# A change to a kernel

A Trainium2 kernel in raw Bass. Each change is traced through the code before it is run; then its result is given, and at the end why.

## The inputs

From the reference program:

~~~python
kernel_name = 'mk_gnn_resnorm_d4_gnn_r8_50d453'
~~~

The reference program's inputs, by name, type and shape:

~~~text
x: float32 [6250, 128]
src: int32 [206250]
dst: int32 [206250]
edge_attr_128: float32 [206250, 128]
edge_type_8: int32 [206250]
L0_gnn_W_emb: float32 [128, 128]
L0_gnn_b_emb: float32 [128]
L0_gnn_bases: float32 [2, 4, 128, 128]
L0_gnn_w_coe: float32 [2, 8, 4]
L0_gnn_self_loop: float32 [2, 128, 128]
L0_gnn_bn_gamma: float32 [2, 128]
L0_gnn_bn_beta: float32 [2, 128]
L0_gnn_bn_mean: float32 [2, 128]
L0_gnn_bn_var: float32 [2, 128]
L2_gnn_W_msg: float32 [128, 128]
L2_gnn_attn_w: float32 [256]
L2_gnn_W_res: float32 [128, 128]
L2_gnn_passthrough_coef: float32 [1]
~~~

## The kernel

This version passes the check below. Parts that the changes do not touch are left out, as marked.

~~~python
from contextlib import ExitStack
import concourse.bass as bass
from concourse import mybir
ALU = mybir.AluOpType
ACT = mybir.ActivationFunctionType
AX = mybir.AxisListType
F32 = mybir.dt.float32
F16 = mybir.dt.float16
BF16 = mybir.dt.bfloat16
I32 = mybir.dt.int32
P = 128
D = 128
NODES, EDGES = 6250, 206250
RELATIONS, BASES, LAYERS = 8, 4, 2
BN_EPS, LN_EPS, LEAKY = 1e-3, 1e-5, 0.01
NT = -(-NODES // P)
# ... lines 17 to 23 left out
REAL_CHUNKS = -(-EDGES // CHUNK)
PAD_DST = 8192
GROUPS, PER = 7, 5
SLOTS = GROUPS * PER
TILE_STEP = SLOTS * P // CHUNK
WIN = 8
# ... lines 30 to 33 left out
QUARTERS, QW, QCOLS = 4, 32, 10
QUADS = QUARTERS * QCOLS
QCHUNKS = QCOLS * P // CHUNK
NQ = NT * QUARTERS
QGROUPS = 2
QPG = NQ // QGROUPS
CELLS = NT + 2
OWN, LEFT = NT, NT + 1
BANK = 512 // QW
BLOCKS = [(b * BANK, min(BANK, NT - b * BANK)) for b in range(-(-NT // BANK))]
BATCH = 4
BATCHES = [range(b, min(b + BATCH, CELLS)) for b in range(0, CELLS, BATCH)]
LASTB = len(BATCHES) - 1
SPIECE = 10
SPIECES = (NT + 1) // SPIECE
REC = 5
TW = RELATIONS * D
GW = 2 * D + RELATIONS
# ... lines 52 to 54 left out
NSEG = NT // SEG
# ... lines 56 to 64 left out
assert (NT + 1) % SPIECE == 0 and LEFT in BATCHES[LASTB] and OWN in BATCHES[LASTB]
# ... lines 66 to 95 left out
def build(nc, ins, out):
# ... lines 97 to 106 left out
    k.table_d = [dram(f"table_{l}", (NPAD * RELATIONS, D)) for l in range(LAYERS)]
# ... lines 108 to 113 left out
    with ExitStack() as ctx:
# ... lines 115 to 117 left out
        both = sb("state_and_spare", [P, 2 * NPAD + NT])
# ... lines 119 to 132 left out
        with ExitStack() as layers:
            inner = lambda name, shape, dt=F32: layers.enter_context(nc.sbuf_tensor(name, shape, dt))
            k.rank8 = inner("rank8", [P, RELATIONS])
            k.iota8 = inner("iota8", [P, RELATIONS])
# ... lines 137 to 139 left out
            k.wr = inner("relation_weights", [P, LAYERS, TW])
# ... lines 141 to 143 left out
            k.norm = inner("norm", [P, NT])
# ... lines 145 to 147 left out
            with ExitStack() as sorted_:
# ... lines 149 to 151 left out
                k.count16 = narrow("count16", [P, NT * QW], F16)
# ... lines 153 to 176 left out
def phase_prepare(nc, k):
    with ExitStack() as ctx:
# ... lines 179 to 198 left out
        wt = sb("wt", [NT, QUARTERS])
        wl = sb("wl", [NT, QUARTERS], I32)
        wlf = sb("wlf", [NT, QUARTERS])
# ... lines 202 to 205 left out
        tiles = sb("tiles", [NT, 3], I32)
        tri = sb("earlier", [P, P])
# ... lines 208 to 213 left out
        coe = sb("coe", [P, LAYERS * RELATIONS * BASES])
# ... lines 215 to 235 left out
        def _(e):
# ... lines 237 to 252 left out
            e.dma_start(wt[:, :], k.wspan_d.rearrange("(t q) -> t q", q=QUARTERS)).then_inc(spans_in, 16)
            e.dma_start(wl[:, :], k.wlo_d.rearrange("(t q) -> t q", q=QUARTERS)).then_inc(spans_in, 16)
# ... lines 255 to 264 left out
        def _(e):
# ... lines 266 to 269 left out
            e.iota(lob[:, :], [[QW * QPG, QGROUPS]], base=0, channel_multiplier=QW,
                   allow_small_or_imprecise_dtypes=True).then_inc(consts, 1)
            e.iota(hib[:, :], [[QW * QPG, QGROUPS]], base=QW - 1, channel_multiplier=QW,
# ... lines 273 to 281 left out
            e.iota(k.iota8[:, :], [[1, RELATIONS]], base=0, channel_multiplier=0,
                   allow_small_or_imprecise_dtypes=True).then_inc(consts, 1)
            e.iota(k.rank8[:, :], [[1, RELATIONS]], base=1, channel_multiplier=0,
# ... lines 285 to 290 left out
            e.iota(k.count16[:, :], [[1, NT * QW]], base=0, channel_multiplier=0,
# ... lines 292 to 294 left out
            e.iota(k.tile32[:, :], [[QW, NT]], base=0, channel_multiplier=0,
# ... lines 296 to 303 left out
        def _(e):
            for t, ap in ((wemb[:, :], a["L0_gnn_W_emb"]),
# ... lines 306 to 309 left out
                          *((bn[i][:, :, :], a["L0_gnn_bn_" + n].rearrange("l f -> (l f)").partition_broadcast(P)
                             .rearrange("p (l f) -> p l f", l=LAYERS))
                            for i, n in enumerate(("gamma", "beta", "mean", "var")))):
# ... lines 313 to 316 left out
            with e.Fori(0, NSEG) as tb:
# ... lines 318 to 320 left out
                for i in range(SEG):
# ... lines 322 to 325 left out
                    e.activation(tsb[:, slot, :], pt[:, bass.ds(t & 1, 1), :].rearrange("p a c -> p (a c)"), ACT.Copy)
                    e.activation(k.self_[:, bass.ds(t, 1), :], pse[:, bass.ds(t & 1, 1), 0:D], ACT.Copy)
                    e.drain().then_inc(t_bank, 1)
                    e.wait_ge(t_bank, t + 3)
                    e.dma_start(k.table_d[0][bass.ds(t * (P * RELATIONS), P * RELATIONS), :]
                                .rearrange("(p r) f -> p (r f)", r=RELATIONS), tsb[:, slot, :]).then_inc(t_out[slot], 16)
# ... lines 332 to 334 left out
        def _(e):
# ... lines 336 to 338 left out
            with e.Fori(0, NSEG) as tb:
# ... lines 340 to 346 left out
                for i in range(SEG):
                    t = tb * SEG + i
                    e.wait_ge(t_bank, t + 1)
                    for h in range(2):
                        e.matmul(pt[:, bass.ds(t & 1, 1), h * 512:(h + 1) * 512], ht[:, i * P:(i + 1) * P],
                                 k.wr[:, 0, h * 512:(h + 1) * 512], start=True, stop=True)
# ... lines 353 to 355 left out
        def _(e):
            e.wait_ge(weights_in, 9 * 16)
            for b in range(BASES):
                for l in range(LAYERS):
                    for r in range(RELATIONS):
                        w = k.wr[:, l, r * D:(r + 1) * D]
                        c = coe[:, (l * RELATIONS + r) * BASES + b:(l * RELATIONS + r) * BASES + b + 1]
# ... lines 363 to 372 left out
            for m, op in enumerate((ALU.min, ALU.max)):
# ... lines 374 to 417 left out
            e.tensor_tensor(tsp[:, :], wlf[:, QUARTERS - 1:], wt[:, QUARTERS - 1:], ALU.add)
# ... lines 419 to 445 left out
def phase_first(nc, k):
    with ExitStack() as ctx:
        sb = lambda name, shape, dt=F32: ctx.enter_context(nc.sbuf_tensor(f"f_{name}", shape, dt))
        pb = lambda name, shape, dt=F32: ctx.enter_context(nc.psum_tensor(f"f_{name}", shape, dt))
# ... lines 450 to 453 left out
        rows = sb("rows", [P, SLOTS, GW])
        hot = sb("hot", [P, SLOTS, P])
        near = sb("near", [P, SLOTS])
        agg = sb("agg", [P, GW])
        small = sb("small", [P, 4, RELATIONS])
# ... lines 459 to 470 left out
        earlier = sb("earlier_hits", [P, QUADS, NT], F16)
        put_row = sb("put_row", [P, QUADS, 3, QW], F16)
        spare16 = k.x.rearrange("p t f -> p (t f)").bitcast(F16)
        mine = spare16[:, 0:NPAD].rearrange("p (j d) -> p j d", d=P)
        at = NPAD
        shot = spare16[:, at:at + 2 * BANK * P].rearrange("p (s j c) -> p s j c", s=2, c=P)
# ... lines 477 to 485 left out
        dhot = sb("dhot", [P, NT, QW], F16)
        xhot = sb("xhot", [P, 2, NT * QW], F16)
# ... lines 488 to 492 left out
        acc = pb("acc", [P, 512])
        pm = pb("pm", [P, 512])
        count_up = cells(pb("count_up", [P, 512])[:, :], False)
        eighths = count_up.rearrange("p (j e) -> p j e", e=RELATIONS)[:, :, 0]
        sort = pb("sort", [P, 512])
        kk = pm[:, :].bitcast(F16)[:, 0:3 * P].rearrange("p (x c) -> p x c", x=3)
        cnt = pb("cnt", [P, QUARTERS, 512])
# ... lines 500 to 513 left out
        def _(e):
            with e.Fori(0, NT) as t:
                for u in range(QUARTERS):
                    c = e.value_load(k.wlo[0:1, bass.ds(t * QUARTERS + u, 1)], min_val=0, max_val=REAL_CHUNKS)
# ... lines 518 to 522 left out
                for g in range(GROUPS):
# ... lines 524 to 529 left out
                    e.dma_start(rows[:, s, D:2 * D],
# ... lines 531 to 533 left out
        def _(e):
            with e.Fori(0, NT) as t:
                for g in range(GROUPS):
# ... lines 537 to 539 left out
                    for j in range(g * PER, (g + 1) * PER):
                        e.indirect_dma_start(
                            out=rows[:, j, 0:D], out_offset=None, in_=k.table_d[0],
# ... lines 543 to 545 left out
        def _(e):
# ... lines 547 to 550 left out
            def rank_quarter(t, u):
                e.wait_ge(cells_made, t + 1)
                e.wait_ge(rank_used, t * QUARTERS + u)
# ... lines 554 to 571 left out
            def place(t):
                e.wait_ge(puts_made, t + 1)
                e.wait_ge(t_sb, t)
                for u in range(QUARTERS):
                    for c in range(QCOLS):
                        a = u * QCOLS + c
                        m = e.matmul(pm[0:CELLS + 1, u * 3 * QW:(u + 1) * 3 * QW], put_col[:, a, :],
                                     put_row[:, a, :, :].rearrange("p x r -> p (x r)"), start=c == 0, stop=c == QCOLS - 1)
                m.then_inc(placed, 1)
            def count(t, b):
                lo, n = BLOCKS[b]
                e.wait_ge(shot_made, t * (len(BLOCKS) + 1) + (b + 2))
                e.wait_ge(cnt_moved, (t * len(BLOCKS) + b) * QUARTERS)
                for i in range(2):
                    for u in range(QUARTERS):
                        q = slice(u * QW, (u + 1) * QW)
                        e.matmul(cnt[:, u, 0:n * QW], shotx[q, i, :], xhot[q, i, lo * QW:(lo + n) * QW],
                                 start=i == 0, stop=False)
                for j in range(n):
                    for u in range(QUARTERS):
                        q = slice(u * QW, (u + 1) * QW)
                        m = e.matmul(cnt[:, u, j * QW:(j + 1) * QW], shot[q, b % 2, j, :], dhot[q, lo + j, :],
# ... lines 594 to 607 left out
            def tile(t, first):
                for g in range(GROUPS):
                    e.wait_ge(gathered[g], (t + 1) * (16 * PER))
                    e.wait_ge(hot_made, t * GROUPS + (g + 1))
                    e.wait_ge(attr_in[g], (t + 1) * 16)
                    if g == 0:
                        e.wait_ge(acc_free, t)
                    for j in range(g * PER, (g + 1) * PER):
                        m = e.matmul(acc[:, 0:GW], hot[:, j, :], rows[:, j, :], start=j == 0, stop=j == SLOTS - 1)
                    m.then_inc(ring, 1)
                    if g == 0 and not first:
                        place(t - 1)
                    if g < QUARTERS:
                        rank_quarter(t, g)
                    if g == QUARTERS:
                        rank_left(t)
                    if not first:
                        if g == 0:
                            turn_keys(t - 1)
                        if g == 1:
                            turn_h(t - 1)
                        if g == 2:
                            self_terms(t - 1)
                        if 2 <= g < 2 + len(BLOCKS):
                            count(t - 1, g - 2)
            tile(0, True)
            with e.Fori(1, NT) as t:
# ... lines 635 to 649 left out
        def _(e):
# ... lines 651 to 653 left out
            with e.Fori(0, NT) as t:
                e.wait_ge(placed, t + 1)
                e.wait_ge(srow_out, t * 16)
                e.activation(key_t[0:CELLS + 1, :, :].rearrange("c x (u r) -> c u x r", r=QW),
                             pm[0:CELLS + 1, 0:QUARTERS * 3 * QW].rearrange("c (u x r) -> c u x r", u=QUARTERS, x=3),
                             ACT.Copy).then_inc(key_moved, 1)
# ... lines 660 to 667 left out
                e.activation(ht[:, :], pm[:, 0:P], ACT.Copy).then_inc(ht_sb, 1)
                e.wait_ge(t_ps, t + 1)
                e.activation(k.self_[:, bass.ds(t, 1), :], pm[:, P:2 * P], ACT.Copy).then_inc(t_sb, 1)
                e.wait_ge(acc_free, t + 1)
                e.dma_start(k.attr_d[:, bass.ds(t * P, P)], agg[:, D:2 * D]).then_inc(attr_out, 16)
                e.wait_ge(stored, t * 16)
                for b, (lo, n) in enumerate(BLOCKS):
                    e.wait_ge(counted, t * len(BLOCKS) + (b + 3))
                    for u in range(QUARTERS):
                        e.activation(mine[:, lo:lo + n, u * QW:(u + 1) * QW],
                                     cnt[:, u, 0:n * QW].rearrange("p (j d) -> p j d", d=QW), ACT.Copy).then_inc(cnt_moved, 1)
                e.wait_ge(cnt_moved, (t + 1) * (len(BLOCKS) * QUARTERS))
# ... lines 680 to 685 left out
        def _(e):
            quads = lambda ap: ap.rearrange("p (u c) -> p u c", c=QCOLS)
            def hits(t):
                e.wait_ge(wrec_in, (t + 1) * (16 * QUARTERS))
                e.tensor_tensor(quads(dl[:, :]), quads(wrec[:, :, 0]),
                                spread(k.wbase[:, bass.ds(t, 1), :].rearrange("p a (u v) -> p (a u) v", u=QUARTERS)[:, :, 0],
# ... lines 692 to 695 left out
                e.scalar_tensor_tensor(target[:, :], wrec[:, :, 3], float(QW), dl[:, :], ALU.mult, ALU.add)
                e.drain()
                e.scalar_tensor_tensor(inw[:, :], dl[:, :], float(QW), inw[:, :], ALU.is_lt, ALU.mult)
# ... lines 699 to 706 left out
            def hits_before(t, u):
                e.wait_ge(ranked, t * QUARTERS + (u + 1))
# ... lines 709 to 711 left out
            def find_left(t):
# ... lines 713 to 716 left out
                e.tensor_scalar(over[:, :], rank[:, :], float(QW), None, ALU.is_ge)
                e.scalar_tensor_tensor(second[:, :], rank[:, :], 2.0 * QW, own[:, :], ALU.is_lt, ALU.mult)
                e.drain()
                e.tensor_tensor(second[:, :], second[:, :], over[:, :], ALU.mult)
                e.tensor_scalar(jump[:, :], jk[:, :], -1.0, 8.0 * OWN, ALU.mult, ALU.add)
# ... lines 722 to 726 left out
            def columns(t):
                e.wait_ge(placed, t)
                e.scalar_tensor_tensor(slot_row[:, :], second[:, :], -float(QW), rank[:, :], ALU.mult, ALU.add)
# ... lines 730 to 737 left out
            def rows_of_slots(t):
# ... lines 739 to 747 left out
                e.tensor_tensor(put_row[:, :, 0, :], repeat(count_up[:, 0:QW], QUADS), spread(slot_row[:, :], QW), ALU.is_equal)
                e.drain()
                e.tensor_tensor(put_row[:, :, 1, :], put_row[:, :, 0, :], spread(source[:, :], QW), ALU.mult)
                e.tensor_tensor(put_row[:, :, 2, :], put_row[:, :, 0, :], spread(target[:, :], QW), ALU.mult)
                e.drain().then_inc(puts_made, 1)
            def take(t):
                e.wait_ge(ring, t * GROUPS + 2 * GROUPS)
                e.wait_ge(attr_out, t * 16)
                e.tensor_copy(agg[:, :], acc[:, 0:GW])
                e.drain().then_inc(acc_free, 1)
            def close(t):
                norm = k.norm[:, bass.ds(t, 1)]
                count = agg[:, 2 * D:]
# ... lines 761 to 771 left out
                e.reduce_sum(norm, small[:, 2, :], AX.X)
                e.drain()
                e.wait_ge(ht_ps, t)
                e.scalar_tensor_tensor(h[:, :], agg[:, 0:D], norm, k.self_[:, bass.ds(t, 1), :].rearrange("p a f -> p (a f)"),
# ... lines 776 to 785 left out
            def keys(t):
                e.wait_ge(key_out, (t + 1) * 2)
                e.tensor_copy(kdi[:, :], key[:, 2, 0:CELLS])
                e.scalar_tensor_tensor(lrow[:, :], key[:, 0, CELLS:], float(P), key[:, 1, LEFT:LEFT + 1], ALU.mult, ALU.add)
                e.drain()
                e.tensor_scalar(kdi[:, :], kdi[:, :], QW - 1, None, ALU.bitwise_and)
# ... lines 792 to 796 left out
                e.tensor_tensor(extra[:, 0:1], kd[:, OWN:OWN + 1], k.tile32[:, bass.ds(t, 1)], ALU.add)
                e.scalar_tensor_tensor(extra[:, 1:2], key[:, 0, CELLS:], float(QW), kd[:, LEFT:LEFT + 1], ALU.mult, ALU.add)
                e.drain()
                e.wait_ge(counted, t * len(BLOCKS) + 2)
                e.tensor_tensor(dhot[:, :, :], repeat(count_up[:, 0:QW], NT), spread(kd[:, 0:NT], QW), ALU.is_equal)
                for i in range(2):
                    e.tensor_scalar(xhot[:, i, :], k.count16[:, :], extra[:, i:i + 1], None, ALU.is_equal)
                e.tensor_tensor(shotx[:, :, :], repeat(count_up[:, 0:P], 2), spread(key[:, 1, OWN:LEFT + 1], P), ALU.is_equal)\
                 .then_inc(shot_made, 1)
            def sources(t, b):
                if b < len(BLOCKS):
                    lo, n = BLOCKS[b]
                    e.wait_ge(counted, t * len(BLOCKS) + (b + 1))
                    e.tensor_tensor(shot[:, b % 2, 0:n, :], repeat(count_up[:, 0:P], n), spread(key[:, 1, lo:lo + n], P),
# ... lines 811 to 815 left out
            def tile(t, first):
                if not first:
                    take(t - 1)
                hits(t)
                base = k.tbase[:, bass.ds(t, 1)]
                for g in range(GROUPS):
                    e.wait_ge(rec_in[g], (t + 1) * 16)
                    e.wait_ge(ring, t * GROUPS + (g + 1))
                    s = slice(g * PER, (g + 1) * PER)
                    e.tensor_scalar(near[:, s], recs[:, s, 0], base, None, ALU.add)
                    e.drain()
                    e.tensor_tensor(hot[:, s, :], repeat(count_up[:, 0:P], PER), spread(near[:, s], P), ALU.is_equal)
                    e.tensor_tensor(rows[:, s, 2 * D:], repeat(k.iota8[:, :], PER),
                                    spread(recs[:, s, 3], RELATIONS), ALU.is_equal).then_inc(hot_made, 1)
                    if g == 0 and not first:
                        close(t - 1)
                    if 1 <= g <= QUARTERS:
                        hits_before(t, g - 1)
                    if not first:
                        if g == 1:
                            keys(t - 1)
                        if 1 <= g <= len(BLOCKS):
                            sources(t - 1, g - 1)
                    if g == QUARTERS:
                        find_left(t)
                    if g == QUARTERS + 1:
                        columns(t)
                rows_of_slots(t)
            tile(0, True)
            with e.Fori(1, NT) as t:
# ... lines 846 to 862 left out
            e.tensor_scalar(lastv[:, 0:1], lastv[:, 0:1], float(QW), 2.0 * NARROW_SPAN, ALU.is_ge, ALU.mult)
# ... lines 864 to 867 left out
            e.tensor_copy(k.most[:, :], lastv[:, 2:3])
            e.wait_ge(scale_ps, 1)
            e.tensor_copy(k.scale[:, 1:2], pm[:, 0:1])
            e.drain()
            e.reciprocal(k.scale[:, 0:1], k.scale[:, 1:2])
def phase_second(nc, k):
    with ExitStack() as ctx:
        sb = lambda name, shape, dt=F32: ctx.enter_context(nc.sbuf_tensor(f"g_{name}", shape, dt))
        pb = lambda name, shape, dt=F32: ctx.enter_context(nc.psum_tensor(f"g_{name}", shape, dt))
        def sem(name):
            k.sems.append(nc.alloc_semaphore(name="g_" + name))
            return k.sems[-1]
        hl = sb("hl", [P, NT, 2 * D], F16)
        rest = sb("rest", [P, SEG, D])
        srow = sb("srow", [P, SPIECES, SPIECE * P], F16)
        shot = sb("shot", [P, SPIECES, SPIECE * P], F16)
        OSLOTS, GSLOTS = 5, 3
        ohot = sb("ohot", [P, OSLOTS, BATCH, RELATIONS * QW], F16)
        grow = sb("grow", [P, GSLOTS, BATCH, 2 * D], F16)
        oslot = lambda b: OSLOTS - 1 if b == LASTB else b % (OSLOTS - 1)
        gslot = lambda b: GSLOTS - 1 if b == LASTB else b % (GSLOTS - 1)
        zsb = sb("zsb", [P, RELATIONS, P])
        lcur = sb("lcur", [P, 1], I32)
        h = sb("h", [P, D])
        pen = sb("pen", [P, NSEG, SW], BF16)
# ... lines 893 to 900 stand in the diff
        srow_in = [sem(f"srow_in{i}") for i in range(SPIECES)]
        cs_in = [sem(f"cs_in{g}") for g in range(NSEG)]
        stored = [sem(f"stored{g}") for g in range(NSEG)]
        s_made, g_ps, g_sb, o_made, scattered = sem("s_made"), sem("g_ps"), sem("g_sb"), sem("o_made"), sem("scattered")
        z_sb, agg_ps, agg_free = sem("z_sb"), sem("agg_ps"), sem("agg_free")
        idx_made, left_in = sem("idx_made"), sem("left_in")
        turned, cd_act, cd_dve, pen_made = sem("turned"), sem("cd_act"), sem("cd_dve"), sem("pen_made")
        turn = sem("turn")
        NB = len(BATCHES)
        BY_ACT = (1, 3, 5)
        BY_DVE = (0, 2, 4, 6)
        TURN_AT = {1: 0, 3: 1, 5: 2, 7: 3, 9: 4, 11: 5, 12: 6}
        PIECE_AT = {0: 0, 1: 1, 4: 2, 6: 3, 9: 4}
        MOVE_AT = (3, 5, 7, 9, 11, 12, 12)
        block = ctx.enter_context(nc.Block())
        def wait_moved(e, t, g):
            if g in BY_ACT:
                e.wait_ge(cd_act, t * len(BY_ACT) + (BY_ACT.index(g) + 1))
            else:
                e.wait_ge(cd_dve, t * len(BY_DVE) + (BY_DVE.index(g) + 1))
        @block.sync
        def _(e):
            def run():
                e.dma_start(k.x[:, :, :], k.ins["x"].rearrange("(t p) f -> p t f", p=P)).then_inc(x_in, 16)
                def piece(t, i):
                    e.dma_start(srow[:, i, :], k.srow_d[bass.ds(t, 1), i * SPIECE:(i + 1) * SPIECE, :]
                                .rearrange("a c p -> (a c p)").partition_broadcast(P)).then_inc(srow_in[i], 16)
                def counts(t, g):
                    e.dma_start(csr[:, g, :], k.cs_d[False][bass.ds(t, 1), :, g * SW:(g + 1) * SW]
                                .rearrange("a p c -> (a p) c")).then_inc(cs_in[g], 16)
                def store(t, g):
                    wait_moved(e, t, g)
                    e.dma_start(k.cd_d[False][bass.ds(t, 1), :, g * SW:(g + 1) * SW].rearrange("a p c -> (a p) c"),
                                cdr[:, g, :]).then_inc(stored[g], 16)
                    e.wait_ge(pen_made, t * NSEG + (g + 1))
                    e.dma_start(k.pen_d[bass.ds(t, 1), :, g * SW:(g + 1) * SW].rearrange("a p c -> (a p) c"),
                                pen[:, g, :]).then_inc(stored[g], 16)
                for i in range(SPIECES):
                    piece(0, i)
                e.wait_ge(hl_made, NSEG)
                e.dma_start(k.hl_d.rearrange("(t p) f -> p t f", p=P), hl[:, :, :]).then_inc(hl_out, 16)
                for g in range(NSEG):
                    counts(0, g)
                def tile(t, final):
                    for g in range(NSEG):
                        if not final and g < SPIECES:
                            e.wait_ge(s_made, t * SPIECES + (g + 1))
                            piece(t + 1, g)
                        if not final:
                            e.wait_ge(turned, t * NSEG + (g + 1))
                            counts(t + 1, g)
                        store(t, g)
                with e.Fori(0, NT - 1) as t:
                    tile(t, False)
                tile(NT - 1, True)
                for g in range(NSEG):
                    e.wait_ge(stored[g], NT * 32)
                e.wait_ge(hl_out, 16)
            only(e, k, False, run)
        @block.gpsimd
        def _(e):
            def run():
                e.wait_ge(hl_out, 16)
                with e.Fori(0, NT) as t:
                    e.wait_ge(idx_made, t + 1)
                    e.wait_ge(scattered, t * NB)
                    e.sem_inc(turn, 1)
                    e.indirect_dma_start(
                        out=grow[:, gslot(LASTB), LEFT - BATCHES[LASTB][0], :], out_offset=None, in_=k.hl_d,
                        in_offset=bass.IndirectOffsetOnAxis(ap=lcur[:, 0:1], axis=0)).then_inc(left_in, 16)
            only(e, k, False, run)
        @block.tensor
# ... lines 973 to 985 stand in the diff
                    e.wait_ge(g_sb, t * NB + (b + 1))
                    e.wait_ge(o_made, t * NB + (b + 1))
                    if b == LASTB:
                        e.wait_ge(left_in, (t + 1) * 16)
                    if b == 0:
                        e.wait_ge(z_sb, t)
                    for i, c in enumerate(BATCHES[b]):
                        for q in range(2):
# ... lines 994 to 1000 stand in the diff
                    if g:
                        wait_moved(e, t, g - 1)
                    else:
                        e.wait_ge(cd_dve, t * len(BY_DVE))
                    for i in range(SEG):
                        m = e.transpose(tps[:, i * P:(i + 1) * P], csr[:, g, i * P:(i + 1) * P], k.ident16[:, :])
                    m.then_inc(turned, 1)
                def transform(t):
                    e.wait_ge(z_sb, t + 1)
                    e.wait_ge(agg_free, t)
                    for r in range(RELATIONS):
                        m = e.matmul(agg[:, 0:D], zsb[:, r, :], k.wr[:, 1, r * D:(r + 1) * D],
                                     start=r == 0, stop=r == RELATIONS - 1)
                    m.then_inc(agg_ps, 1)
                e.wait_ge(hl_made, NSEG)
                with e.Fori(0, NT) as t:
                    gather(t, 0)
                    for b in range(1, NB):
                        gather(t, b)
                        scatter(t, b - 1)
                        if b in TURN_AT:
                            turn_counts(t, TURN_AT[b])
                    scatter(t, LASTB)
                    transform(t)
            only(e, k, False, run)
        @block.scalar
        def _(e):
            def run():
                with e.Fori(0, NT) as t:
                    for b in range(NB):
# ... lines 1031 to 1037 stand in the diff
                            e.wait_ge(turned, t * NSEG + (g + 1))
                            e.wait_ge(stored[g], t * 32)
                            e.activation(cdr[:, g, :], tps, ACT.Copy).then_inc(cd_act, 1)
                    e.wait_ge(scattered, (t + 1) * NB)
                    e.wait_ge(agg_ps, t)
                    e.activation(zsb[:, :, :].rearrange("p r (u d) -> p u r d", d=QW),
                                 zps[:, :, 0:RELATIONS * QW].rearrange("p u (r d) -> p u r d", d=QW), ACT.Copy).then_inc(z_sb, 1)
                roots(e, k, 1)
            only(e, k, False, run)
        @block.vector
        def _(e):
            def run():
                def split(tb):
                    x = k.spare[:, bass.ts(tb, SEG), :]
                    part = [hl[:, bass.ts(tb, SEG), i * D:(i + 1) * D] for i in range(2)]
                    e.tensor_scalar(part[0], x, k.scale[:, 0:1], None, ALU.mult)
                    e.drain()
                    e.scalar_tensor_tensor(rest[:, :, :], x, k.scale[:, 0:1], part[0], ALU.mult, ALU.subtract)
                    e.drain()
                    e.tensor_copy(part[1], rest[:, :, :])
                    e.drain().then_inc(hl_made, 1)
                def piece(t, i, first):
                    done = next(b for b in range(NB) if min((i + 1) * SPIECE - 1, OWN) in BATCHES[b])
                    e.wait_ge(srow_in[i], (t + 1) * 16)
                    if not first:
                        e.wait_ge(g_ps, t * NB - (NB - done - 1))
                    e.tensor_scalar(shot[:, i, :], srow[:, i, :], k.pcol1[:, 0:1], None, ALU.is_equal).then_inc(s_made, 1)
                def targets(t, b, first):
                    if OSLOTS - 1 <= b < LASTB:
                        e.wait_ge(scattered, t * NB + (b - (OSLOTS - 1) + 1))
                    elif not first:
                        e.wait_ge(scattered, t * NB - (0 if b == LASTB else OSLOTS - 1 - b))
                    for i, c in enumerate(BATCHES[b]):
                        m = e.tensor_scalar(ohot[:, oslot(b), i, :], k.count16[:, 0:RELATIONS * QW],
                                            k.key_r[:, bass.ds(t, 1), c:c + 1].rearrange("p a c -> p (a c)"), None, ALU.is_equal)
                    m.then_inc(o_made, 1)
                def move_counts(t, g):
                    e.wait_ge(stored[g], t * 32)
                    if g in BY_DVE:
                        e.wait_ge(turned, t * NSEG + (g + 1))
                        e.tensor_copy(cdr[:, g, :], tps)
                        e.drain().then_inc(cd_dve, 1)
                    else:
                        wait_moved(e, t, g)
                    e.tensor_scalar(pen[:, g, :], cdr[:, g, :], 0.0, FAR, ALU.is_equal, ALU.mult).then_inc(pen_made, 1)
                def close(t):
                    e.wait_ge(agg_ps, t + 1)
                    e.scalar_tensor_tensor(h[:, :], agg[:, 0:D], k.norm[:, bass.ds(t, 1)],
                                           k.self_[:, bass.ds(t, 1), :].rearrange("p a f -> p (a f)"), ALU.mult, ALU.add)
                    e.drain().then_inc(agg_free, 1)
                    e.tensor_tensor(h[:, :], h[:, :], k.bns[:, 1, :], ALU.mult)
                    e.drain()
                    e.tensor_tensor(h[:, :], h[:, :], k.bnb[:, 1, :], ALU.add)
                    e.drain()
                    x = k.x[:, bass.ds(t, 1), :].rearrange("p a f -> p (a f)")
                    e.scalar_tensor_tensor(x, h[:, :], 0.0, x, ALU.max, ALU.add)
                    e.drain()
                    tile_stats(e, k, x, t)
                def tile(t, first):
                    e.wait_ge(left_in, t * 16)
                    e.tensor_copy(lcur[:, :], k.lidx[:, bass.ds(t, 1)]).then_inc(idx_made, 1)
                    for b in range(NB):
                        if b in PIECE_AT:
                            piece(t, PIECE_AT[b], first)
                        targets(t, b, first)
                        if b == OSLOTS - 2 and not first:
                            close(t - 1)
                        for g in range(NSEG):
                            if MOVE_AT[g] == b:
                                move_counts(t, g)
                with e.Fori(0, NSEG) as tb:
                    split(tb)
                e.tensor_scalar(k.norm[:, :], k.norm[:, :], k.scale[:, 1:2], None, ALU.mult)
                e.wait_ge(x_in, 16)
                e.drain()
                tile(0, True)
                with e.Fori(1, NT) as t:
                    tile(t, False)
                close(NT - 1)
                normalize(e, k, 1)
            only(e, k, False, run)
def phase_layer(nc, k, l):
    with ExitStack() as ctx:
        sb = lambda name, shape, dt=F32: ctx.enter_context(nc.sbuf_tensor(f"{name}_{l}", shape, dt))
        pb = lambda name, shape, dt=F32: ctx.enter_context(nc.psum_tensor(f"{name}_{l}", shape, dt))
        def sem(name):
            k.sems.append(nc.alloc_semaphore(name=f"l{l}_{name}"))
            return k.sems[-1]
        first = l == 0
        gw = GW if first else D
        recs = sb("recs", [P, SLOTS, REC])
        rows = sb("rows", [P, SLOTS, gw])
        hot = sb("hot", [P, SLOTS, P])
        near = sb("near", [P, SLOTS])
        agg = sb("agg", [P, gw])
        h = sb("h", [P, D])
        acc = pb("acc", [P, 512])
        rec_in = [sem(f"rec_in{g}") for g in range(GROUPS)]
        gathered = [sem(f"gathered{g}") for g in range(GROUPS)]
        turn = sem("turn")
        count_bank = pb("count_up", [P, 512])
        count_up = cells(count_bank[:, :], False)
        ring, hot_made, acc_free = sem("ring"), sem("hot_made"), sem("acc_free")
        if first:
            wrec = sb("wrec", [P, WPT * WSLOTS, REC])
            key = sb("key", [P, WPT * WSLOTS])
# ... lines 1144 to 1149 left out
            small = sb("small", [P, 4, RELATIONS])
# ... lines 1151 to 1153 left out
            wps = pb("wps", [P, WBANKS, 512])
            pm = pb("pm", [P, 512])
            pt = pb("pt", [P, 1024])
# ... lines 1157 to 1162 left out
        else:
# ... lines 1164 to 1168 left out
            banks = pb("tps", [P, 3, 1024])
# ... lines 1170 to 1175 left out
        def rounds(e, body, before=None, after=None, wide=False):
            done = counter(e, f"rounds_{l}_{wide}")
            with e.Fori(0, NT) as t:
# ... lines 1179 to 1181 left out
                with e.Fori(0, span, WIN_STEP * TILE_STEP) as r:
                    body(t, r, e.snap(done, min_val=0, max_val=1 << 20))
                    e.reg_add(done, done, 1)
                if after:
                    after(t)
            return e.snap(done, min_val=0, max_val=1 << 20)
        @block.sync
        def _(e):
            def run():
# ... lines 1191 to 1201 left out
                def body(t, r, b, wide):
                    if first:
                        for q in range(WPT):
                            lo = e.value_load(k.wlo[0:1, bass.ds(t * QUARTERS + q * WIN // QW, 1)], min_val=0, max_val=REAL_CHUNKS)
                            e.reg_mov(wch, lo)
# ... lines 1207 to 1215 left out
                    for g in range(GROUPS):
# ... lines 1217 to 1222 left out
                        if first:
                            e.dma_start(rows[:, s, D:2 * D],
# ... lines 1225 to 1239 left out
        def _(e):
            def run():
                def body(t, r, b):
                    for g in range(GROUPS):
# ... lines 1244 to 1246 left out
                        for j in range(g * PER, (g + 1) * PER):
                            e.indirect_dma_start(
                                out=rows[:, j, 0:D], out_offset=None, in_=k.table_d[l],
# ... lines 1250 to 1254 left out
        def _(e):
            def run():
# ... lines 1257 to 1263 left out
                def body(t, r, b, wide):
                    q = 0
                    for g in range(GROUPS):
# ... lines 1267 to 1279 left out
                        for j in range(g * PER, (g + 1) * PER):
                            m = e.matmul(acc[:, 0:gw], hot[:, j, :], rows[:, j, :], start=j == 0, stop=j == SLOTS - 1)
                        m.then_inc(ring, 1)
                        if not first:
                            continue
# ... lines 1285 to 1292 left out
                def after(t):
# ... lines 1294 to 1297 left out
                    for i in range(2):
                        e.matmul(pt[:, i * 512:(i + 1) * 512], ht[:, :], k.wr[:, 1, i * 512:(i + 1) * 512],
# ... lines 1300 to 1306 left out
        def _(e):
            def run():
                if first:
                    e.sem_inc(moved, WBANKS)
                def body(t, r, b, wide):
                    if not first:
                        for g in range(GROUPS):
# ... lines 1314 to 1316 left out
                            e.activation(cdr[wide][:, g, :], tps[wide][g % 3], ACT.Copy).then_inc(moved, 1)
# ... lines 1318 to 1325 left out
                    for q in range(WPT):
                        e.wait_ge(counted, b * WPT + (q + 1 + 4))
                        e.activation(mine.rearrange("p (c d) -> p c d", d=P)[:, :, q * WIN:(q + 1) * WIN],
                                     wps[:, q % WBANKS, 0:WC].rearrange("p (c w) -> p c w", w=WIN), ACT.Copy).then_inc(moved, 1)
# ... lines 1330 to 1333 left out
                def after(t):
                    e.wait_ge(ht_ps, t + 1)
                    e.activation(ht[:, :], pm[:, 0:P], ACT.Copy).then_inc(ht_sb, 1)
                    e.wait_ge(t_ps, t + 1)
                    e.wait_ge(t_out, t * 16)
                    e.activation(tsb[:, :], pt[:, :], ACT.Copy)
                    e.activation(k.self_[:, bass.ds(t, 1), :], pm[:, P:2 * P], ACT.Copy).then_inc(t_sb, 1)
                    e.wait_ge(t_sb, t + 1)
                    e.dma_start(k.table_d[1][bass.ts(t, P * RELATIONS), :].rearrange("(p r) f -> p (r f)", r=RELATIONS),
# ... lines 1343 to 1356 left out
        def _(e):
            def run():
# ... lines 1359 to 1363 left out
                def before(t):
                    e.memset(agg[:, :], 0.0)
# ... lines 1366 to 1381 left out
                def body(t, r, b, wide):
# ... lines 1383 to 1386 left out
                    for g in range(GROUPS):
# ... lines 1388 to 1393 left out
                        if first:
                            m = e.tensor_tensor(rows[:, s, 2 * D:], repeat(k.iota8[:, :], PER),
                                                spread(recs[:, s, 3], RELATIONS), ALU.is_equal)
                        m.then_inc(hot_made, 1)
                        if not first:
# ... lines 1399 to 1401 left out
                            continue
# ... lines 1403 to 1412 left out
                    e.tensor_tensor(agg[:, :], agg[:, :], acc[:, 0:gw], ALU.add).then_inc(acc_free, 1)
# ... lines 1414 to 1420 left out
                def after(t):
                    e.drain()
                    norm = k.norm[:, bass.ds(t, 1)]
                    if first:
                        count = agg[:, 2 * D:]
                        e.tensor_scalar(small[:, 0, :], count, 1.0, None, ALU.max)
                        e.scalar_tensor_tensor(small[:, 1, :], count, 0.0, k.rank8[:, :], ALU.is_gt, ALU.mult)
                        e.tensor_copy(k.attr[:, bass.ds(t, 1), :].rearrange("p a f -> p (a f)"), agg[:, D:2 * D])
# ... lines 1429 to 1437 left out
                        e.reduce_sum(norm, small[:, 2, :], AX.X)
                        e.drain()
                        e.wait_ge(ht_ps, t)
                    e.scalar_tensor_tensor(h[:, :], agg[:, 0:D], norm, k.self_[:, bass.ds(t, 1), :].rearrange("p a f -> p (a f)"),
# ... lines 1442 to 1467 left out
def normalize(e, k, nth, made=None, rows=None):
# ... lines 1469 to 1472 left out
    x = (k.x if rows is None else rows)[:, :, :]
# ... lines 1474 to 1478 left out
def phase_sum_to_source(nc, k):
    with ExitStack() as ctx:
# ... lines 1481 to 1494 left out
        def _(e):
            def program(wide):
                for h in range(2):
                    with e.Fori(0, NSEG) as tb:
# ... lines 1499 to 1504 left out
        def _(e):
            def program(wide):
# ... lines 1507 to 1509 left out
                for h in range(2):
                    with e.Fori(0, NSEG) as tb:
# ... lines 1512 to 1517 left out
        def _(e):
            e.sem_inc(used, SEG)
            def batch(wide, h, tb, start, stop):
                for i in range(SEG):
# ... lines 1522 to 1530 left out
                    for q, w in enumerate(weights):
# ... lines 1532 to 1536 left out
            def program(wide):
                for h in range(2):
# ... lines 1539 to 1541 left out
                    with e.Fori(1, NSEG - 1) as tb:
# ... lines 1543 to 1555 left out
        def _(e):
            def program(wide):
                for h in range(2):
                    e.wait_ge(used, SEG + (h + 1) * NT)
                    for s in range(NSEG // 2, NSEG):
                        e.activation(total[:, h * HALF + s * HSEG:h * HALF + (s + 1) * HSEG], acc[:, s, 0:HSEG], ACT.Copy,
# ... lines 1562 to 1565 left out
        def _(e):
            with e.Fori(0, NSEG) as tb:
# ... lines 1568 to 1575 left out
            with e.Fori(0, NSEG) as tb:
# ... lines 1577 to 1592 left out
def phase_attention(nc, k):
    with ExitStack() as ctx:
        sb = lambda name, shape, dt=F32: ctx.enter_context(nc.sbuf_tensor("a_" + name, shape, dt))
        pb = lambda name, shape, dt=F32: ctx.enter_context(nc.psum_tensor("a_" + name, shape, dt))
# ... lines 1597 to 1630 left out
        def wait_weighed(e, chunk, j):
            if j in ON_POOL:
                e.wait_ge(pool_weighed, chunk * len(ON_POOL) + ON_POOL.index(j) + 1)
            else:
                e.wait_ge(weighed, chunk * (SEG - len(ON_POOL)) + (j - sum(i < j for i in ON_POOL) + 1))
        psum = pb("psum", [P, 8, 512])
# ... lines 1637 to 1639 left out
        def _(e):
# ... lines 1641 to 1660 left out
            def program(wide):
                with e.Fori(0, NSEG - 1) as tg:
# ... lines 1663 to 1668 left out
        def _(e):
            e.memset(ones[:, :], 1.0).then_inc(consts, 1)
            e.memset(k.msg[:, :, D:D + 1], 1.0).then_inc(consts, 1)
            with e.Fori(0, NSEG) as tb:
                e.wait_ge(xt_ps, tb)
                e.tensor_copy(xs, k.x[:, bass.ts(tb, SEG), :].rearrange("p a f -> p (a f)")).then_inc(xs_made, 1)
            def program(wide):
                with e.Fori(0, NSEG) as tg:
# ... lines 1677 to 1689 left out
        def _(e):
# ... lines 1691 to 1693 left out
            with e.Fori(0, NSEG) as tb:
# ... lines 1695 to 1713 left out
            with e.Fori(0, NSEG) as tg:
# ... lines 1715 to 1721 left out
                for first, lo, hi in ((True, 0, 1), (False, 1, NSEG)):
                    with ExitStack() as loop:
                        hb = 0 if first else loop.enter_context(e.Fori(lo, hi))
# ... lines 1725 to 1734 left out
        def _(e):
            e.wait_ge(weights_in, 5 * 16)
            e.activation(sig[:, :], coef[:, :], ACT.Exp, scale=-1.0).then_inc(coef_exp, 1)
            with e.Fori(0, NSEG) as tb:
                e.wait_ge(xt_ps, tb + 1)
                e.wait_ge(msg_ps, tb * SEG)
                e.activation(xt, bank2(0)[:, 0:SW], ACT.Copy).then_inc(xt_sb, 1)
                e.wait_ge(frow_ps, tb + 1)
                e.activation(frow[:, bass.ts(tb, SW)].rearrange("p (s c) -> p s c", s=2), psum[:, 2:4, 0:SW // 2], ACT.Copy)\
                 .then_inc(frow_sb, 1)
                for i in range(SEG):
                    e.wait_ge(msg_ps, tb * SEG + (i + 1))
                    e.activation(k.msg[:, bass.ds(tb * SEG + i, 1), 0:D].rearrange("p a f -> p (a f)"),
                                 psum[:, 4 + i % 4, 0:D], ACT.Copy).then_inc(msg_act, 1)
            e.wait_ge(msg_dve, NT)
            for i, factor in enumerate((LEAKY, -LEAKY, 1 - LEAKY)):
                e.activation(leaky_from[:, i, :], score[:, 0, :], ACT.Copy, scale=factor).then_inc(sig_made, 1)
            e.wait_ge(sig_made, 3)
            with e.Fori(0, NSEG) as tg:
                e.wait_ge(uv_made, tg + 1)
                e.activation(leaky_to, bank2(2)[:, 0:SW], ACT.Copy).then_inc(leaky_moved, 1)
                with e.Fori(0, NSEG) as hb:
# ... lines 1757 to 1769 left out
        def _(e):
# ... lines 1771 to 1778 left out
            with e.Fori(0, NSEG) as tb:
# ... lines 1780 to 1863 left out
            def program(wide):
                group(wide, 0, True, False)
                with e.Fori(1, NSEG - 1) as tg:
# ... lines 1867 to 1873 left out
def phase_edge_sum(nc, k):
    with ExitStack() as ctx:
# ... lines 1876 to 1890 left out
        def _(e):
            e.dma_start(attr[:, :, :].rearrange("p t f -> p (t f)"), k.attr_d).then_inc(attr_in, 16)
            def program(wide):
                with e.Fori(0, NT) as t:
# ... lines 1895 to 1905 left out
        def _(e):
            e.sem_inc(used, NSEG)
            def program(wide):
                n = D if wide else 2 * D
                with e.Fori(0, NT) as t:
# ... lines 1911 to 1925 left out
        def _(e):
            e.sem_inc(taken, 2)
            with e.Fori(0, NSEG) as tb:
                split_rows(e, k.x, parts, rest[:, :, :], tb, parts_made)
            e.wait_ge(attr_in, 16)
            def program(wide):
                with e.Fori(0, NT) as t:
# ... lines 1933 to 1973 left out
~~~

## The check

Each version is built for the chip and then run in the instruction-level simulator with its race detector on. The run must end, and the outputs must be finite and agree with the reference within bounds. A version can fail by a data race, a semaphore race, a deadlock, NaN or inf, wrong values, a read of memory that it has not written, or a refusal by the build. The simulator fills memory that was never written with NaN and refuses most reads of bytes that still belong to an earlier tile.

## Change 1, to the kernel above

~~~diff
--- before.py
+++ after.py
@@ -893,8 +893,8 @@
         spare16 = k.spare.rearrange("p t f -> p (t f)").bitcast(F16)
         csr = spare16[:, 0:NPAD].rearrange("p (g c) -> p g c", g=NSEG)
         cdr = spare16[:, NPAD:].rearrange("p (g c) -> p g c", g=NSEG)
-        zps = pb("zps", [P, QUARTERS, 512])
-        gps = pb("gps", [P, 2, 512])
+        zps = pb("zps", [P, QUARTERS, RELATIONS * QW])
+        gps = pb("gps", [P, 2, 2, 512])
         tps = pb("tps", [P, 512])[:, :].bitcast(F16)[:, 0:SW]
         agg = pb("agg", [P, 512])
         x_in, hl_made, hl_out = sem("x_in"), sem("hl_made"), sem("hl_out")
@@ -973,13 +973,16 @@
         def _(e):
             def run():
                 def gather(t, b):
-                    e.wait_ge(g_sb, t * NB + b)
+                    if b:
+                        e.wait_ge(g_sb, t * NB + (b - 1))
+                    else:
+                        e.wait_ge(scattered, t * NB)
                     e.wait_ge(s_made, t * SPIECES + (min(BATCHES[b][-1], OWN) // SPIECE + 1))
                     for i, c in enumerate(BATCHES[b]):
                         if c == LEFT:
                             continue
                         rows = hl[:, bass.ds(t, 1), :].rearrange("p a f -> p (a f)") if c == OWN else hl[:, c, :]
-                        m = e.matmul(gps[:, i // 2, i % 2 * 2 * D:(i % 2 + 1) * 2 * D],
+                        m = e.matmul(gps[:, b % 2, i // 2, i % 2 * 2 * D:(i % 2 + 1) * 2 * D],
                                      shot[:, c // SPIECE, c % SPIECE * P:(c % SPIECE + 1) * P], rows, start=True, stop=True)
                     m.then_inc(g_ps, 1)
                 def scatter(t, b):
@@ -994,7 +997,8 @@
                             for u in range(QUARTERS):
                                 s = slice(u * QW, (u + 1) * QW)
                                 m = e.matmul(zps[:, u, 0:RELATIONS * QW], grow[s, gslot(b), i, q * D:(q + 1) * D],
-                                             ohot[s, oslot(b), i, :], start=c == 0 and q == 0, stop=c == LEFT and q == 1)
+                                             ohot[s, oslot(b), i, :], start=c == 0 and q == 0 and u % 2 == 0,
+                                             stop=c == LEFT and q == 1 and u % 2 == 1)
                     m.then_inc(scattered, 1)
                 def turn_counts(t, g):
                     e.wait_ge(cs_in[g], (t + 1) * 16)
@@ -1031,7 +1035,7 @@
                         e.wait_ge(g_ps, t * NB + (b + 1))
                         e.wait_ge(scattered, t * NB + (b - (GSLOTS - 1) + 1 if GSLOTS - 1 <= b < LASTB else 0))
                         n = len([c for c in BATCHES[b] if c != LEFT])
-                        e.activation(grow[:, gslot(b), 0:n, :], gps[:, :, :].rearrange("p a (i f) -> p (a i) f", i=2)[:, 0:n, :],
+                        e.activation(grow[:, gslot(b), 0:n, :], gps[:, b % 2, :, :].rearrange("p a (i f) -> p (a i) f", i=2)[:, 0:n, :],
                                      ACT.Copy).then_inc(g_sb, 1)
                         if TURN_AT.get(b) in BY_ACT:
                             g = TURN_AT[b]
~~~

### Trace

1. The hunks, in order.
   - PSUM: `zps` goes from `[P, QUARTERS, 512]` to `[P, QUARTERS, RELATIONS * QW]`. `gps` goes from `[P, 2, 512]` to `[P, 2, 2, 512]`.
   - `gather`: the wait on `g_sb` at `t * NB + b` becomes `t * NB + (b - 1)` for b > 0, and `scattered >= t * NB` for b = 0. The output gains index `b % 2`.
   - `scatter`: `start` is kept only for even u and `stop` only for odd u.
   - Scalar engine: the copy reads `gps[:, b % 2, :, :]`.

2. Space. `RELATIONS * QW` is 8 * 32 = 256 fp32, or 1024 bytes. `zps` is 4096 bytes (2 banks), `gps` is 8192 (4 banks), and `tps` and `agg` take one bank each. The sum is 8 banks, as before (4 + 2 + 1 + 1), so space fits exactly. With 1 KiB per u, u = 0 and 1 lie in the first bank of `zps`, and u = 2 and 3 in the second.

3. Shapes. One gather matmul writes 2 * D = 256 columns at offset 0 or 256 of a 512-column bank, so it stays inside one bank. The scalar read `gps[:, b % 2, :, :].rearrange("p a (i f) -> p (a i) f", i=2)` has the same shape as before. A scatter output of 256 columns at u * 256 also stays inside one bank. The read `zps[:, :, 0:RELATIONS * QW]` covers all four quarters under the new stride.

4. Can `gather` overwrite a `gps` half that is still being read? NT = 49, CELLS = 51, NB = 13, LASTB = 12. At b = 2 the half is 0, last used by batch 0. The wait is `g_sb >= t*13 + 1`, which is the copy of batch 0. At b = 7 the half is 1, last used by b = 5, and the wait asks for t*13 + 6, the sixth copy. At b = 12 it asks for t*13 + 11, the copy of b = 10. Each wait names exactly the copy two batches back.

5. Tile boundary. At b = 0 of tile t the half is 0, last used by b = 12 of tile t-1. The new wait on `scattered` concerns the tensor engine's own increments. The copy is covered earlier on that queue: `scatter(t-1, 12)` ran `e.wait_ge(g_sb, t * NB + (b + 1))`, which is t*13 in the new count, before its matmuls. All thirteen copies are therefore done. At b = 1 half 1 was last used by b = 11, covered by the same wait. For t = 0 the value is 0 and nothing has been written yet.

6. Does the weaker wait leave another access unordered? The wait also implied that earlier scalar work had finished. `turn_counts` still calls `wait_moved` for the `tps` reader, `transform` waits on `z_sb` and `agg_free`, and `scatter` waits on `g_sb`, `o_made` and, at b = 0, `z_sb >= t`. `shot` pieces are rewritten only after `g_ps`, whose increments have not moved. The reuse of `grow` by the scalar copies is held by the scalar engine's own wait on `scattered`. Each reuse has a named wait.

7. Deadlock. The copy of b = 5 needs `scattered >= t*13 + 4`, which is `scatter(3)`; the queue issues that after `gather(4)` and before `gather(5)`. `gather(5)` needs only `g_sb >= t*13 + 4`, the copy of b = 3. The b = 0 wait needs increments from the preceding tile, already issued. No cycle forms. `scattered` still has a single incrementing engine, so its values stay monotone.

8. Accumulation flags. The loops run q outside u, so the first four matmuls of a tile are u = 0 with `start`, u = 1 without, u = 2 with, u = 3 without. By the Trainium skill's PSUM page, a first matmul clears the bits of the whole 2 KiB bank over the quadrants written. u = 1 then finds clear bits in its columns and overwrites. Later matmuls accumulate in disjoint columns. If writes land in issue order, the values are right. The last `stop` falls on u = 1 and u = 3, after every matmul of that bank; on this chip the stop flag has no effect on data. The shared-bank flag scheme holds arithmetically.

9. Which rows of the array does each u use? `s = slice(u * QW, (u + 1) * QW)` selects partitions 32u to 32u+31 for both `grow[s, ...]` and `ohot[s, ...]`, so K = 32 and the row tile is 32u. The output `zps[:, u, ...]` spans all 128 partitions. In the inner loop u = 0 on row tile 0 is followed at once by u = 1 on row tile 32, with no wait between them. Before the change they wrote banks 0 and 1 of `zps`; now both write one bank in the same four quadrants.

10. Does queue order close this? The Trainium skill's TensorE page has matmuls on distinct row groups run concurrently, about 4 ns apart at the start, and finish in order. Finishing in order does not separate streams of 256 columns. Its PSUM page states that different row tiles may not access the same PSUM bank at the same time, that software must synchronize them, and that two such writes into one bank and quadrant raise the collision error at 4 or more fp32 columns. Each write here has 256. The pair u = 0, 1 and the pair u = 2, 3 both meet that condition, for each cell and each q, starting at `scatter(0, 0)`.

11. Does any line order the pair? The only increment, `m.then_inc(scattered, 1)`, follows the whole batch, and the waits stand before the loops. Between u = 0 and u = 1 there is nothing. The old 512-column stride gave each row tile its own bank and kept them apart. `cnt` in the first phase also gives each quarter a bank.

12. Weighing. Double buffering of `gps`, space, flags and progress all hold. One fault remains: unordered writes from different row tiles into one `zps` bank, present in the first scatter and on every schedule that lets those tiles overlap. If the check treats tensor queue order as sufficient across row tiles, the values come out right and the version passes; the printed lines cannot settle that. The forecast is a PSUM bank conflict on `zps`.

Verdict before the run: it fails with a data race (chance of passing: 36 in 100).

### Result

The version failed with a data race.

~~~text
PsumBankConflict: PSUM bank conflict (core 0): PE WRITE(g_zps) and the earlier PE WRITE(g_zps) both use PSUM bank 0, partitions 0-31, and nothing orders them: the earlier instruction is PE instruction #17719 and engine PE is only synchronized with PE instructions through #17714. PSUM collision: two Tensor Engine matmuls from different row tiles (stationary operands at SBUF partitions 0 and 32, tiling mode 32x128) write the same PSUM bank quadrant (partitions 0-127 and 0-127) without ordering. The PE array runs different row tiles of one tiling mode concurrently; on trn2 this is NRT error 1004 (PSUM_COLLISION) at 4 or more fp32 columns per matmul and silently wrong sums at 1-2 columns.
Prior Instruction I-2904 :  PE Matmult wait:S[g_z_sb]>=R[PE_PE_run_fori_2876_i_snap_2879] out=[dt.float32@g_zps_set:[[1024, 128], [1, 256]]] in=[dt.float16@g_ohot_set:[[5120, 32], [1, 256]], dt.float16@g_grow_set:[[3072, 32], [1, 128]]] start_tensor_calc=True stop_tensor_calc=False tile_size=(32, 128) tile_position=(0, 0) 
Current Instruction I-2905 :  PE Matmult out=[dt.float32@g_zps_set+256:[[1024, 128], [1, 256]]] in=[dt.float16@g_ohot_set+163840:[[5120, 32], [1, 256]], dt.float16@g_grow_set+98304:[[3072, 32], [1, 128]]] start_tensor_calc=False stop_tensor_calc=False tile_size=(32, 128) tile_position=(32, 0) 
~~~

## Trying a fix

Steps 9 to 11 found this: I-2904 (u = 0, row tile 0) and I-2905 (u = 1, row tile 32) write bank 0 of g_zps unordered; synchronization ends at #17714, before #17719. Even and odd u need completion waits between them, within and across batches.

~~~diff
--- before.py
+++ after.py
@@ -964,5 +964,5 @@
                 with e.Fori(0, NT) as t:
                     e.wait_ge(idx_made, t + 1)
-                    e.wait_ge(scattered, t * NB)
+                    e.wait_ge(scattered, t * (2 * NB))
                     e.sem_inc(turn, 1)
                     e.indirect_dma_start(
@@ -977,5 +977,5 @@
                         e.wait_ge(g_sb, t * NB + (b - 1))
                     else:
-                        e.wait_ge(scattered, t * NB)
+                        e.wait_ge(scattered, t * (2 * NB))
                     e.wait_ge(s_made, t * SPIECES + (min(BATCHES[b][-1], OWN) // SPIECE + 1))
                     for i, c in enumerate(BATCHES[b]):
@@ -993,12 +993,14 @@
                     if b == 0:
                         e.wait_ge(z_sb, t)
-                    for i, c in enumerate(BATCHES[b]):
-                        for q in range(2):
-                            for u in range(QUARTERS):
-                                s = slice(u * QW, (u + 1) * QW)
-                                m = e.matmul(zps[:, u, 0:RELATIONS * QW], grow[s, gslot(b), i, q * D:(q + 1) * D],
-                                             ohot[s, oslot(b), i, :], start=c == 0 and q == 0 and u % 2 == 0,
-                                             stop=c == LEFT and q == 1 and u % 2 == 1)
-                    m.then_inc(scattered, 1)
+                    for v in range(2):
+                        e.wait_ge(scattered, t * (2 * NB) + (2 * b + v))
+                        for i, c in enumerate(BATCHES[b]):
+                            for q in range(2):
+                                for u in range(v, QUARTERS, 2):
+                                    s = slice(u * QW, (u + 1) * QW)
+                                    m = e.matmul(zps[:, u, 0:RELATIONS * QW], grow[s, gslot(b), i, q * D:(q + 1) * D],
+                                                 ohot[s, oslot(b), i, :], start=c == 0 and q == 0 and u % 2 == 0,
+                                                 stop=c == LEFT and q == 1 and u % 2 == 1)
+                        m.then_inc(scattered, 1)
                 def turn_counts(t, g):
                     e.wait_ge(cs_in[g], (t + 1) * 16)
@@ -1034,5 +1036,5 @@
                     for b in range(NB):
                         e.wait_ge(g_ps, t * NB + (b + 1))
-                        e.wait_ge(scattered, t * NB + (b - (GSLOTS - 1) + 1 if GSLOTS - 1 <= b < LASTB else 0))
+                        e.wait_ge(scattered, t * (2 * NB) + (2 * (b - (GSLOTS - 1) + 1) if GSLOTS - 1 <= b < LASTB else 0))
                         n = len([c for c in BATCHES[b] if c != LEFT])
                         e.activation(grow[:, gslot(b), 0:n, :], gps[:, b % 2, :, :].rearrange("p a (i f) -> p (a i) f", i=2)[:, 0:n, :],
@@ -1043,5 +1045,5 @@
                             e.wait_ge(stored[g], t * 32)
                             e.activation(cdr[:, g, :], tps, ACT.Copy).then_inc(cd_act, 1)
-                    e.wait_ge(scattered, (t + 1) * NB)
+                    e.wait_ge(scattered, (t + 1) * (2 * NB))
                     e.wait_ge(agg_ps, t)
                     e.activation(zsb[:, :, :].rearrange("p r (u d) -> p u r d", d=QW),
@@ -1069,7 +1071,7 @@
                 def targets(t, b, first):
                     if OSLOTS - 1 <= b < LASTB:
-                        e.wait_ge(scattered, t * NB + (b - (OSLOTS - 1) + 1))
+                        e.wait_ge(scattered, t * (2 * NB) + 2 * (b - (OSLOTS - 1) + 1))
                     elif not first:
-                        e.wait_ge(scattered, t * NB - (0 if b == LASTB else OSLOTS - 1 - b))
+                        e.wait_ge(scattered, t * (2 * NB) - (0 if b == LASTB else 2 * (OSLOTS - 1 - b)))
                     for i, c in enumerate(BATCHES[b]):
                         m = e.tensor_scalar(ohot[:, oslot(b), i, :], k.count16[:, 0:RELATIONS * QW],
~~~

Each pass uses one row tile per zps bank, and the next pass waits for its completion, across batches too. Even u starts each bank; odd u then finds clear bits and overwrites. All other waits on scattered double to whole-batch values, at most 1274. No semaphore or PSUM bank is added, and gps stays double-buffered. The risks are a miscounted wait, or a second fault hidden behind the first, such as an objection to the shared start and stop flags. Chance of passing: 86 in 100.

The patched version passed the check.

The run confirms that the reordered version builds, ends without a race and gives values within bounds; it was not run on a chip. The patch cures the fault: completion waits separate the even and odd passes, within a batch and across batches, while `gps` stays double-buffered. It gives up the overlap of all four row tiles, leaving two at a time. The doubled thresholds were tested only together.

## Why change 1 failed

The rule is on the Trainium skill's PSUM page: different row tiles may not access one PSUM bank at the same time, and software must order them. Before the change, the 512-column stride of `zps` gave each u its own bank, so no order between row tiles was needed.

A chip would be harmed: that page measured error 1004 at 4 or more fp32 columns, and these writes have 256.

The trace in hindsight. The forecast was right, and by the true cause; steps 9 to 11 decided it. One word is too strong: step 7 says `gather(5)` needs only `g_sb`, but `gather` also waits on `s_made`; the fault does not turn on it.

Step 12 left one doubt, whether the check takes tensor queue order as sufficient across row tiles. The message settles that it does not, and the PSUM page had already settled it for the chip. The first failure left the double buffering of `gps` (steps 4 to 7) and the shared-bank flags (step 8) not run to the end. The patched version keeps both and passes, with more waits in `scatter` than those steps weighed.

To carry over. When a change packs several PSUM outputs into one bank, check whether the matmuls that write them run on different row tiles with no completion wait between them: correct `start` flags do not make those concurrent writes safe.
